# A change to a kernel

A Trainium2 kernel in raw Bass. Each change is traced through the code before it is run; then its result is given, and at the end why.

## The inputs

From the reference program:

~~~python
kernel_name = 'mk_seq_postln_d2_jaxref_r8_bf52e7'
~~~

The reference program's inputs, by name, type and shape:

~~~text
L0_attn_x: float32 [1, 2048, 128]
L0_attn_W_DKV: float32 [128, 32]
L0_attn_W_UK: float32 [32, 128]
L0_attn_W_UV: float32 [32, 128]
L0_attn_W_UQ: float32 [128, 128]
L0_attn_W_O: float32 [128, 128]
L0_ffn_weight_fp8: float32 [128, 128]
L0_ffn_bias: float32 [128]
L0_ffn_input_scale: float32 [1]
L0_ffn_weight_scale: float32 [1]
L1_attn_gamma: float32 [128]
L1_attn_beta: float32 [128]
L1_attn_W_proj: float32 [128, 128]
L1_attn_b_proj: float32 [128]
L1_attn_W_fc: float32 [128, 128]
L1_attn_b_fc: float32 [128]
L1_attn_W_bc: float32 [128, 128]
L1_attn_b_bc: float32 [128]
L1_attn_W_x1: float32 [128, 96]
L1_attn_b_x1: float32 [96]
L1_attn_W_dt1: float32 [64, 128]
L1_attn_b_dt1: float32 [128]
L1_attn_A_log1: float32 [128, 16]
L1_attn_D1: float32 [128]
L1_attn_W_x2: float32 [128, 96]
L1_attn_b_x2: float32 [96]
L1_attn_W_dt2: float32 [64, 128]
L1_attn_b_dt2: float32 [128]
L1_attn_A_log2: float32 [128, 16]
L1_attn_D2: float32 [128]
L1_ffn_Wqkv: float32 [6, 128, 3072]
L1_ffn_q_scale: float32 [6, 64]
L1_ffn_k_scale: float32 [6, 64]
L1_ffn_Wo: float32 [6, 1024, 128]
L1_ffn_ln_g: float32 [6, 128]
L1_ffn_ln_b: float32 [6, 128]
L1_ffn_W1: float32 [6, 128, 682]
L1_ffn_b1: float32 [6, 682]
L1_ffn_W2: float32 [6, 341, 128]
L1_ffn_b2: float32 [6, 128]
~~~

## The kernel

This version passes the check below. Parts that the changes do not touch are left out, as marked.

~~~python
from collections import namedtuple
import itertools
from contextlib import ExitStack
import concourse.bass as bass
from concourse import mybir
ALU = mybir.AluOpType
ACT = mybir.ActivationFunctionType
AX = mybir.AxisListType
F32 = mybir.dt.float32
BF16 = mybir.dt.bfloat16
U32 = mybir.dt.uint32
P = 128
# ... lines 13 to 15 left out
CHUNKS = T // CH
# ... lines 17 to 110 left out
AHEADS = 16
AD = P // AHEADS
LATENT = 32
PAIRS = AHEADS // 2
# ... lines 115 to 120 left out
UNITS = [4 * (b + 1) for b in range(CHUNKS)]
# ... lines 122 to 171 left out
                        pe.wait_ge(s.rest, k - 1)
                    if i == 1:
                        pe.wait_ge(s.ckept, b + 1)
                    w, x = (WQ, c.xa[:, 1 + CH * b:1 + CH * (b + 1)]) if i == 0 else (WK, CT[:, CH * b:CH * (b + 1)])
                    pe.matmul(c.ps[:, 4 + k % 2, :], w[:, :], x, start=True, stop=True).then_inc(s.proj, 1)
            for t in range(TILES):
                if t >= 8:
                    pe.wait_ge(s.vkept, t // 4 - 1)
                mm = pe.matmul(c.ps[:, 6 + (t // 4) % 2, (t % 4) * P:(t % 4 + 1) * P], CT[:, t * P:(t + 1) * P], WV[:, :],
                               start=True, stop=True)
                if t % 4 == 3:
                    mm.then_inc(s.vdone, 1)
            for b in range(CHUNKS):
                pe.matmul(c.ps[:, b, :], c.avg[:, :], c.xa[:, 1 + CH * b:1 + CH * (b + 1)], start=True, stop=True).then_inc(s.mean, 1)
        @block.scalar
        def _(act):
            for k in range(8):
                i, b = k // 4, k % 4
                act.wait_ge(s.proj, k + 1)
                act.activation(PART[:, i, 0, CH * b:CH * (b + 1)], c.ps[:, 4 + k % 2, :], ACT.Copy).then_inc(s.first, 1)
                act.wait_ge(s.rest, k + 1)
                act.activation(PART[:, i, 1, CH * b:CH * (b + 1)], REST[:, k % 2, :], ACT.Copy).then_inc(s.second, 1)
        @block.vector
        def _(dve):
            dve.memset(m.va[:, :, :, :], 1.0).then_inc(s.zeroed, 1)
            dve.wait_ge(s.zeroed, 1)
            for b in range(CHUNKS):
                dve.wait_ge(s.latent, b + 1)
                dve.tensor_copy(CT[:, CH * b:CH * (b + 1)], c.ps[0:LATENT, b, :]).then_inc(s.ckept, 1)
            def third(k):
                i, b = k // 4, k % 4
                dve.wait_ge(s.second, k + 1)
                dve.tensor_tensor(PART[:, i, 2, CH * b:CH * (b + 1)], REST[:, k % 2, :],
                                  PART[:, i, 1, CH * b:CH * (b + 1)], ALU.subtract).then_inc(s.third, 1)
            for k in range(8):
                i, b = k // 4, k % 4
                dve.wait_ge(s.first, k + 1)
                if k >= 2:
                    dve.wait_ge(s.third, k - 1)
                dve.tensor_tensor(REST[:, k % 2, :], c.ps[:, 4 + k % 2, :], PART[:, i, 0, CH * b:CH * (b + 1)],
                                  ALU.subtract).then_inc(s.rest, 1)
                if k >= 1:
                    third(k - 1)
            third(7)
            for b in range(CHUNKS):
                dve.wait_ge(s.vdone, b + 1)
                dve.tensor_copy(m.va[:, 4 * b:4 * b + 4, :, 0:AD],
                                c.ps[:, 6 + b % 2, :].rearrange("p (t h e) -> p t h e", t=4, e=AD)).then_inc(s.vkept, 1)
            for b in range(CHUNKS):
                dve.wait_ge(s.mean, b + 1)
                dve.tensor_tensor(c.xb[:, 1 + CH * b:1 + CH * (b + 1)], c.xa[:, 1 + CH * b:1 + CH * (b + 1)], c.ps[:, b, :],
                                  ALU.subtract).then_inc(s.centered, 1)
CROWS = 32 + VW
ALL_STEPS = [(p, b) for p in range(PAIRS) for b in (range(CHUNKS) if p % 2 == 0 else reversed(range(CHUNKS)))]
FIRST_UNIT = [sum(UNITS[b] for _, b in ALL_STEPS[:st]) for st in range(len(ALL_STEPS) + 1)]
ROOM = (4, 5, 7)
CAUSAL_COUNTERS = ("vs_ready p1_scored p1_maxed m_neg m_a m_b m_c m_d m_turned m_kept s_done exped attended "
                   "ctx_left ctx_turned ctx_sum ctx_done")
def after(eng, counter, count):
    if count > 0:
        eng.wait_ge(counter, count)
ALL_UNITS_AC = FIRST_UNIT[-1]
STEP_OF = [st for st, (_, b) in enumerate(ALL_STEPS) for _ in range(UNITS[b])]
PACE = ((0, 4), (1, 12), (8, 24), (20, 40), (36, 56), (100, 121), (116, 137), (180, 201), (196, 217), (260, 281),
        (276, 297), (292, 308), (304, 316), (312, 320), (320, 320))
def search_width(k):
    b = ALL_STEPS[STEP_OF[k]][1]
    i, j = (k - FIRST_UNIT[STEP_OF[k]]) // (b + 1), (k - FIRST_UNIT[STEP_OF[k]]) % (b + 1)
    return P // 2 + ((i + 1) * P if j == b else CH)
def score_width(n):
    return P + CH - max(0, n - FIRST_UNIT[STEP_OF[n]] - 4 * ALL_STEPS[STEP_OF[n]][1]) * P
SEARCHED = [0] + list(itertools.accumulate(search_width(k) for k in range(ALL_UNITS_AC)))
SCORED = [0] + list(itertools.accumulate(score_width(n) for n in range(ALL_UNITS_AC)))
def searched(n):
    for (n0, a0), (n1, a1) in zip(PACE, PACE[1:]):
        if n <= n1:
            share = (SCORED[n] - SCORED[n0]) / (SCORED[n1] - SCORED[n0])
            width = SEARCHED[a0] + share * (SEARCHED[a1] - SEARCHED[a0])
            return min(a for a in range(a0, a1 + 1) if SEARCHED[a] >= width - 1e-6)
def turned_at(st):
# ... lines 252 to 258 stand in the diff
        uses += [("p1", k) for k in range(2 * searched(n), 2 * searched(n + 1))]
        uses += [("ctx", st) for st in range(len(ALL_STEPS)) if CONTEXT_AT[st] == n]
        uses += [("max", st) for st in range(len(ALL_STEPS)) if TURN_AT[st] == n]
    uses += [("ctx", len(ALL_STEPS) - 1)]
    return {u: (ROOM[k % 3], uses[k - 3] if k >= 3 else None) for k, u in enumerate(uses)}
def causal_phase(nc, c, m, q_stack, k_stack, mask_qk, mask_kq, ahead):
    with ExitStack() as ctx:
        def sb(name, shape, dt=F32):
            return ctx.enter_context(nc.sbuf_tensor("ac_" + name, shape, dt))
        QS = sb("QS", [P, 2, T], BF16)
        KS = sb("KS", [P, 2, T], BF16)
        VS = sb("VS", [P, 2, TILES, 2 * VW])
        MQK = sb("MQK", [P, 2, P], BF16)
        MKQ = sb("MKQ", [P, 2, P], BF16)
        EYE = sb("EYE", [P, 2, P], BF16)
        PM = sb("PM", [P, 2, CHUNKS, 4, 2])
        NM = sb("NM", [P, 4, 2])
        NR = sb("NR", [P, 4, 2])
        M3 = sb("M3", [P, 4, P], BF16)
        PT = sb("PT", [P, 4, 2, CH])
        ZERO = sb("ZERO", [P, CH])
        PICK = sb("PICK", [P, CROWS])
        CX = sb("CX", [P, CH])
        LI = sb("LI", [P, 2, 4, 2])
        s = Counters(nc, ctx, "ac_", CAUSAL_COUNTERS)
        d = Counters(nc, ctx, "acd_", "stack0 stack1 masks zero")
        stack = (d.stack0, d.stack1)
        m3 = M3[:, :, :].rearrange("p t (s r) -> p t s r", s=2)
        room = room_uses()
        STEPS = range(len(ALL_STEPS))
        block = ctx.enter_context(nc.Block())
        def bank(kind, k):
            return c.ps[:, room[kind, k][0], :]
        @block.sync
        def _(sp):
            for dst, src in ((MQK, mask_qk), (MKQ, mask_kq), (EYE, c.ident_bf)):
                for h in range(2):
                    for half in range(2):
                        sp.dma_start(dst[64 * h:64 * h + 64, half, :], src[64 * half:64 * half + 64, :]).then_inc(d.masks, 16)
            for p in range(PAIRS):
                u = p % 2
                after(sp, s.ctx_done, CHUNKS * (p - 1))
                for dst, src in ((QS, q_stack), (KS, k_stack)):
                    for h in range(2):
                        sp.dma_start(dst[64 * h:64 * h + USED, u, :],
                                     src[2 * p + h:2 * p + h + 1, :, :].rearrange("h r t -> (h r) t")).then_inc(stack[u], 16)
            for early in ahead:
                load_early(sp, early)
        @block.gpsimd
        def _(pool):
            pool.memset(ZERO[:, :], 0.0)
            pool.tensor_tensor(PICK[:, :], c.ident[:, 0:CROWS], c.ident[:, 64:64 + CROWS], ALU.add)
            pool.memset(M3[:, :, :], 0.0).then_inc(d.zero, 1)
            def values(p):
                after(pool, s.ctx_done, CHUNKS * (p - 1))
                pool.tensor_copy(VS[:, p % 2, :, :], m.va[:, :, 2 * p:2 * p + 2, :].rearrange("p t h e -> p t (h e)"))\
                    .then_inc(s.vs_ready, 1)
            def maxima(st):
                pool.wait_ge(s.m_neg, st + 1)
                after(pool, s.m_turned, st)
                pool.tensor_copy(m3[:, :, :, 0], NM[:, :, :]).then_inc(s.m_a, 1)
                pool.wait_ge(s.m_a, st + 1)
                pool.tensor_tensor(NR[:, :, :], NM[:, :, :], m3[:, :, :, 0], ALU.subtract).then_inc(s.m_b, 1)
                pool.wait_ge(s.m_b, st + 1)
                pool.tensor_copy(m3[:, :, :, 1], NR[:, :, :]).then_inc(s.m_c, 1)
                pool.wait_ge(s.m_c, st + 1)
                pool.tensor_tensor(m3[:, :, :, 2], NR[:, :, :], m3[:, :, :, 1], ALU.subtract).then_inc(s.m_d, 1)
            values(0)
            for st in STEPS:
                maxima(st)
                if st % CHUNKS == 1 and st // CHUNKS + 1 < PAIRS:
                    values(st // CHUNKS + 1)
        @block.tensor
        def _(pe):
            pe.wait_ge(d.masks, 192)
            pe.wait_ge(d.zero, 1)
            def vacated(kind, k):
                before = room[kind, k][1]
                if before is not None and before[0] == "p1":
                    pe.wait_ge(s.p1_maxed, before[1] + 1)
                if before is not None and before[0] == "max":
                    pe.wait_ge(s.m_kept, before[1] + 1)
                if before is not None and before[0] == "ctx":
                    pe.wait_ge(s.ctx_done, before[1] + 1)
            def p1(first, h):
                st = STEP_OF[first]
                p, b = ALL_STEPS[st]
                u, n = p % 2, first - FIRST_UNIT[st]
                i, j = n // (b + 1), n % (b + 1)
                last = j == b
                w = (i + 1) * P if last else CH
                q0 = CH * b + P * i
                k = 2 * first + h
                rows = slice(64 * h, 64 * h + 64)
                if n == 0 and h == 0 and st % CHUNKS == 0:
                    pe.wait_ge(stack[u], (p // 2) * 64 + 64)
                vacated("p1", k)
                mm = pe.matmul(bank("p1", k)[:, 0:w], QS[64 * h:64 * h + USED, u, q0:q0 + P],
                               KS[64 * h:64 * h + USED, u, CH * j:CH * j + w], start=True, stop=not last)
                if last:
                    for half in range(2):
                        mm = pe.matmul(bank("p1", k)[:, w - P:w], EYE[rows, half, :], MQK[rows, half, :],
                                       start=False, stop=half == 1)
                mm.then_inc(s.p1_scored, 1)
            def maxima(st):
                pe.wait_ge(s.m_d, st + 1)
                vacated("max", st)
                m_bank = bank("max", st).bitcast(BF16)
                for i in range(4):
                    mm = pe.transpose(m_bank[:, i * P:(i + 1) * P], M3[:, i, :], c.ident_bf[:, :])
                mm.then_inc(s.m_turned, 1)
            def s2(st, j, h):
                p, b = ALL_STEPS[st]
                u = p % 2
                n = FIRST_UNIT[st] + j
                q0 = max(0, j - 4 * b) * P
                rows = slice(64 * h, 64 * h + 64)
                after(pe, s.exped, n - 1)
                if j == 0:
                    pe.wait_ge(s.m_kept, st + 1)
                mm = pe.matmul(c.ps[:, 2 * (n % 2) + h, q0:CH], KS[64 * h:64 * h + USED, u, P * j:P * (j + 1)],
                               QS[64 * h:64 * h + USED, u, CH * b + q0:CH * (b + 1)], start=True, stop=j < 4 * b)
                if j >= 4 * b:
                    for half in range(2):
                        mm = pe.matmul(c.ps[:, 2 * (n % 2) + h, q0:q0 + P], EYE[rows, half, :], MKQ[rows, half, :],
                                       start=False, stop=half == 1)
                mm.then_inc(s.s_done, 1)
            def attend(st, j):
                p, b = ALL_STEPS[st]
                u = p % 2
                n = FIRST_UNIT[st] + j
                pe.wait_ge(s.exped, n + 2)
                if j == 0:
                    after(pe, s.ctx_left, st)
                    if st % CHUNKS == 0:
                        pe.wait_ge(s.vs_ready, p + 1)
                    if b == 0:
                        for h in range(2):
                            pe.matmul(c.ps[64 + 32 * h:64 + 32 * h + VW, 6, :], ZERO[:, 0:VW], ZERO[:, :],
                                      start=True, stop=False, skip_group_check=True)
                for e in range(2):
                    q0 = max(0, j + e - 4 * b) * P
                    for h in range(2):
                        row = 64 * e + 32 * h
                        mm = pe.matmul(c.ps[row:row + VW, 6, q0:CH], VS[:, u, j + e, h * VW:(h + 1) * VW],
                                       PT[:, (n + e) % 4, h, q0:CH], start=(j == 0 and q0 == 0),
                                       stop=j == UNITS[b] - 2, skip_group_check=True)
                mm.then_inc(s.attended, 1)
            def turn_context(st):
                pe.wait_ge(s.ctx_left, st + 1)
                vacated("ctx", st)
                o_bank = bank("ctx", st)
                for i in range(4):
                    mm = pe.matmul(o_bank[:, i * CROWS:(i + 1) * CROWS], CX[:, i * P:(i + 1) * P],
                                   PICK[:, :], start=i == 0, stop=True, skip_group_check=True)
                mm.then_inc(s.ctx_turned, 1)
            pe.matmul(c.ps[:, 6, :], ZERO[:, 0:P], ZERO[:, :], start=True, stop=True)
            def search(first, last):
                for n in range(first, last):
                    for h in range(2):
                        p1(n, h)
            search(0, searched(0))
            maxima(0)
            for n in range(ALL_UNITS_AC):
                st = STEP_OF[n]
                p0, p2 = searched(n), searched(n + 1)
                if p0 < p2:
                    p1(p0, 0)
                s2(st, n - FIRST_UNIT[st], 1)
                s2(st, n - FIRST_UNIT[st], 0)
                if p0 < p2:
                    p1(p0, 1)
# ... lines 431 to 439 stand in the diff
            turn_context(len(STEPS) - 1)
        @block.scalar
        def _(act):
            act.wait_ge(d.zero, 1)
            def leave(st):
                act.wait_ge(s.attended, FIRST_UNIT[st + 1] // 2)
                after(act, s.ctx_turned, st)
                act.activation(CX[:, :], c.ps[:, 6, :], ACT.Copy).then_inc(s.ctx_left, 1)
            def keep_maxima(st):
                p, b = ALL_STEPS[st]
                m_bank = bank("max", st).bitcast(BF16)
                act.wait_ge(s.m_turned, st + 1)
                for h in range(2):
                    mm = act.activation(QS[64 * h:64 * h + 3, p % 2, CH * b:CH * (b + 1)], m_bank[64 * h:64 * h + 3, 0:CH], ACT.Copy)
                mm.then_inc(s.m_kept, 1)
            keep_maxima(0)
            for n in range(ALL_UNITS_AC):
                st = STEP_OF[n]
                j = n - FIRST_UNIT[st]
                q0 = max(0, j - 4 * ALL_STEPS[st][1]) * P
                act.wait_ge(s.s_done, 2 * n + 2)
# ... lines 461 to 467 stand in the diff
            leave(len(STEPS) - 1)
        @block.vector
        def _(dve):
            dve.wait_ge(d.zero, 1)
            def p1_max(st, n):
                b = ALL_STEPS[st][1]
                i, j = n // (b + 1), n % (b + 1)
                w = (i + 1) * P if j == b else CH
                for h in range(2):
                    k = 2 * (FIRST_UNIT[st] + n) + h
                    dve.wait_ge(s.p1_scored, k + 1)
                    dve.tensor_reduce(PM[:, st % 2, j, i, h:h + 1], bank("p1", k)[:, 0:w], AX.X, ALU.max,
                                      negate=True).then_inc(s.p1_maxed, 1)
                    if n == 0 and h == 0 and st >= 2:
                        lowest(st - 1)
            def lowest(st):
                b = ALL_STEPS[st][1]
                dve.wait_ge(s.p1_maxed, 2 * FIRST_UNIT[st + 1])
                after(dve, s.m_d, st)
                dve.tensor_reduce(NM[:, :, :], PM[:, st % 2, 0:b + 1, :, :].rearrange("p j i s -> p i s j"), AX.X,
                                  ALU.min).then_inc(s.m_neg, 1)
            def context(st):
                p, b = ALL_STEPS[st]
                o = bank("ctx", st)[:, 0:4 * CROWS].rearrange("p (i r) -> p i r", r=CROWS)
                dve.wait_ge(s.ctx_turned, st + 1)
                after(dve, s.ctx_done, st - 1)
                dve.reciprocal(LI[:, st % 2, :, :], o[:, :, AD::32]).then_inc(s.ctx_sum, 1)
                dve.wait_ge(s.ctx_sum, st + 1)
                for h in range(2):
                    first = p * 2 * AD + h * AD
                    mm = dve.tensor_tensor(m.ctx[:, 4 * b:4 * b + 4, first:first + AD],
                                           o[:, :, 32 * h:32 * h + AD], LI[:, st % 2, :, h:h + 1].to_broadcast([P, 4, AD]), ALU.mult)
                mm.then_inc(s.ctx_done, 1)
            def search(first, last):
                for n in range(first, last):
                    p1_max(STEP_OF[n], n - FIRST_UNIT[STEP_OF[n]])
            search(0, searched(0))
            lowest(0)
            for n in range(ALL_UNITS_AC):
                search(searched(n), searched(n + 1))
                if searched(n) < ALL_UNITS_AC == searched(n + 1):
                    lowest(STEPS[-1])
                if n in CONTEXT_AT:
                    context(CONTEXT_AT.index(n))
            context(len(STEPS) - 1)
POST_COUNTERS = ("centered w_turned w_kept w_sum o_sum bias_done set ct_turned ct_kept c_done summed squared v_done logged rooted half newton refined "
                 "x1 clipped low bits unit magic rounded q_done squared2 v2_done logged2 rooted2 left")
def quant_weights(nc, ctx, loaded, w_o, w8, bias, in_scale, w_scale):
    def sb(name, shape, dt=F32):
        return ctx.enter_context(nc.sbuf_tensor("qw_" + name, shape, dt))
    WO = sb("WO", [P, P])
    W8 = sb("W8", [P, P])
    BIAS = sb("BIAS", [P, 1])
    SI = sb("SI", [P, 1])
    SW = sb("SW", [P, 1])
    return Early((WO, W8, BIAS, SI, SW),
                 [(WO[:, :], w_o), (W8[:, :], w8), (BIAS[:, :], bias.rearrange("(p a) -> p a", a=1)),
                  (SI[:, :], in_scale.rearrange("(a b) -> a b", a=1).broadcast_to([P, 1])),
                  (SW[:, :], w_scale.rearrange("(a b) -> a b", a=1).broadcast_to([P, 1]))], loaded)
def quant_phase(nc, c, m, w):
    with ExitStack() as ctx:
        def sb(name, shape, dt=F32):
            return ctx.enter_context(nc.sbuf_tensor("qz_" + name, shape, dt))
        WO, W8, BIAS, SI, SW = w.tensors
        WOC = sb("WOC", [P, P])
        W8C = sb("W8C", [P, P])
        SUMS = sb("SUMS", [P, 2])
        MEANS = sb("MEANS", [P, 2])
        BIASC = sb("BIASC", [P, 1])
        RSI = sb("RSI", [P, 1])
        SIW = sb("SIW", [P, 1])
        CT = sb("CT", [P, CHUNKS, CH])
        SQ = sb("SQ", [P, CHUNKS, CH])
        SQ2 = sb("SQ2", [P, CHUNKS, CH])
        RS = sb("RS", [P, CHUNKS, CH])
        RS2 = sb("RS2", [P, CHUNKS, CH])
        X1 = sb("X1", [P, CHUNKS, CH])
        XQ = sb("XQ", [P, CHUNKS, CH])
        UNIT = sb("UNIT", [P, CH])
        s = Counters(nc, ctx, "qz_", POST_COUNTERS)
# ... lines 548 to 1284 left out
def local_phase(nc, c, wqkv, q_scale, k_scale, wo, ln_g, ln_b, w1, b1, w2, b2, tables):
    with ExitStack() as ctx:
# ... lines 1287 to 1499 left out
        def _(pe):
            pe.wait_ge(tables.loaded, 48)
            pe.wait_ge(d.vec, 1)
            def attend(G, n, par, g, slot, p, ffn):
                need(pe, s.pt_kept, G + 1)
                need(pe, s.ot_kept, G)
                pe.wait_ge(windows[g], n * 48 + 48)
                if ffn is not None:
                    piece_left(p, ffn)
                for i in range(2):
                    for b, v in enumerate((VA, VB)):
                        for a in range(2):
                            h = 2 * i + a
                            m = pe.matmul(ot_bank[DH * a:DH * (a + 1), i, HALF * b:HALF * (b + 1)], v[0:SPAN, slot, g, h, :],
                                          PTS[0:SPAN, par, h * P + HALF * b:h * P + HALF * (b + 1)],
                                          start=True, stop=True, skip_group_check=True)
                m.then_inc(s.attended, 1)
# ... lines 1517 to 1609 left out
            def step(k, j, g, p=None, ffn=None):
# ... lines 1611 to 1629 left out
                if within(G):
                    attend(G, n, g % 2, g, j % 2, p, ffn)
# ... lines 1632 to 1957 left out
~~~

## The check

Each version is built for the chip and then run in the instruction-level simulator with its race detector on. The run must end, and the outputs must be finite and agree with the reference within bounds. A version can fail by a data race, a semaphore race, a deadlock, NaN or inf, wrong values, a read of memory that it has not written, or a refusal by the build. The simulator fills memory that was never written with NaN and refuses most reads of bytes that still belong to an earlier tile.

## Change 1, to the kernel above

~~~diff
--- before.py
+++ after.py
@@ -252,7 +252,7 @@
     ready = min(n for n in range(ALL_UNITS_AC) if searched(n + 1) >= min(FIRST_UNIT[st + 1] + 1, ALL_UNITS_AC))
     return min(ready + 1, FIRST_UNIT[st] - 1)
 TURN_AT = [turned_at(st) for st in range(len(ALL_STEPS))]
-CONTEXT_AT = [FIRST_UNIT[st + 1] + 2 for st in range(len(ALL_STEPS))]
+CONTEXT_AT = [FIRST_UNIT[st + 1] + 3 for st in range(len(ALL_STEPS))]
 def room_uses():
     uses = [("p1", k) for k in range(2 * searched(0))] + [("max", 0)]
     for n in range(ALL_UNITS_AC):
@@ -326,7 +326,7 @@
             values(0)
             for st in STEPS:
                 maxima(st)
-                if st % CHUNKS == 1 and st // CHUNKS + 1 < PAIRS:
+                if st % CHUNKS == 2 and st // CHUNKS + 1 < PAIRS:
                     values(st // CHUNKS + 1)
         @block.tensor
         def _(pe):
@@ -431,9 +431,9 @@
                 search(p0 + 1, p2)
                 if n in CONTEXT_AT:
                     turn_context(CONTEXT_AT.index(n))
-                if n >= 2 and n % 2 == 0:
-                    before = STEP_OF[n - 2]
-                    attend(before, n - 2 - FIRST_UNIT[before])
+                if n >= 3 and n % 2 == 1:
+                    before = STEP_OF[n - 3]
+                    attend(before, n - 3 - FIRST_UNIT[before])
                 if n in TURN_AT:
                     maxima(TURN_AT.index(n))
             attend(STEP_OF[-1], UNITS[ALL_STEPS[-1][1]] - 2)
@@ -461,7 +461,7 @@
                 after(act, s.attended, n // 2 - 1)
                 act.activation(PT[:, n % 4, :, q0:CH], c.ps[:, 2 * (n % 2):2 * (n % 2) + 2, q0:CH], ACT.Exp,
                                scale=A_SCALE).then_inc(s.exped, 1)
-                if j == 0 and st >= 1:
+                if j == 1 and st >= 1:
                     leave(st - 1)
                 if n in TURN_AT:
                     keep_maxima(TURN_AT.index(n))
~~~

### Trace

1. The hunks in order.
 - `CONTEXT_AT` moves from `FIRST_UNIT[st + 1] + 2` to `+ 3`: the order of uses of PSUM banks 4, 5, 7, and the turn of `CX`.
 - Pool calls `values` at `st % CHUNKS == 2` instead of 1: `VS`, `vs_ready`.
 - PE calls `attend` at odd n for units n-3 and n-2: `PT`, bank 6, `attended`.
 - ACT calls `leave` at `j == 1`: bank 6, `CX`, `ctx_left`.

2. Numbers. `UNITS` is 4, 8, 12, 16; each pair takes 40 units, 320 in all. `FIRST_UNIT` runs 0, 4, 12, 24, 40, 56, 68, 76, 80, ..., 308, 316, 320. Every entry is a multiple of 4.

3. Is every unit attended once? n=3 attends 0 and 1, n=5 attends 2 and 3, n=319 attends 316 and 317. The trailing `attend(..., UNITS[...] - 2)` takes 318 and 319. That makes 160 increments, and as steps begin on even units no couple crosses a step.

4. Does attend read finished `PT`? `pe.wait_ge(s.exped, n + 2)` with n=0 needs 2, so units 0 and 1 are exponentiated. At loop n the count is n-1, which `after(pe, s.exped, n - 1)` in `s2` already required. The late attend adds no wait on exp(n).

5. Can ACT overwrite a `PT` slot too soon? `PT[:, n % 4]` held unit n-4. The wait `attended >= n // 2 - 1` covers couples up to n//2-2, which contains n-4. For n=4 it needs 1, supplied by PE at n=3; for n=8 it needs 3, supplied at n=7 by attend(4). For n=318 it needs 158, and PE at 317 gives the 158th. In each case PE at n-1 or before supplies it without exp(n), so there is no cycle.

6. Does `leave` meet the last attend of its step? For step 0 it runs on ACT after exp(5), and waits `attended >= 2`. PE gives that at n=5, attending 2 and 3, after `s2(5)`. In general F+1 on both sides. Its other wait, `ctx_turned >= st`, comes from F[st]+3, earlier than F[st+1]+1 even for a 4-unit step (F[st]+5).

7. Bank 6 between steps: the first attend of step 1 is at n=7, with `after(pe, s.ctx_left, st)` before the zeroing or starting matmul. `leave(0)` came at ACT n=5. At n=7 `turn_context(0)` precedes attend and waits `ctx_left >= 1`. `CX` is rewritten only after `ctx_turned`. Had the turn stayed at +2, it would still follow the leave; at +3 there is a whole unit of margin.

8. Do the lists stay in range? Step 30 turns at 316+3=319, the last iteration. Step 31 gives 323, outside the loop, and is served by the trailing `turn_context` and `context`, with `room_uses` appending `("ctx", last)` once. Adjacent entries differ by at least 4, so `index(n)` is unique.

9. Does the rotation of banks 4, 5, 7 still match PE order? PE issues p1, then context, then maxima at each n; `room_uses` lists p1, ctx, max, and is recomputed from the new `CONTEXT_AT`. `vacated` waits by kind on the use three places back. DVE runs search(n) then context(n), the same order. A p1 after a ctx waits `ctx_done`, whose DVE work needs the turn and scores that PE issues earlier and, where a `lowest` comes before it on DVE, Pool's `m_d`. A `m_kept` wait points to a turn at an earlier n, where ACT needs attends no later than that n.

10. Does Pool block in `values`? After maxima(4q+2) it waits `ctx_done >= 4q`, given at F[4q]+3. The next job, maxima(4q+3), is wanted when search passes F[4q+4]. `PACE` leads by about 20 units, so that is near F[4q]+20; for q=1, near n=60 against 43. DVE `lowest(4q+3)` needs only maxima(4q+2). The consumer of `vs_ready` is at F[4q+4]+3, far later. `VS` slot p%2 was last read by pair p-2, covered by the same wait.

11. End of the search: the last scores come at n=311, with context(29) now also at 311 on both PE and DVE. `lowest(31)` precedes it on DVE and needs `m_d >= 31`, from maxima(30), whose inputs are already searched. Step 31's turn at 312 then waits for Pool without needing anything later on PE.

12. QS and KS refill waits the same `ctx_done`, due at F+3, while the first p1 of the new pair is near F+19. Counters and shapes are otherwise unaltered. The riskiest access is ACT's read of bank 6 in the moved `leave`; it is closed by `act.wait_ge(s.attended, FIRST_UNIT[st + 1] // 2)` before and `after(pe, s.ctx_left, st)` behind. Lines around `turned_at` are partly absent, but its printed return keeps turns before their steps. The forecast is a pass.

Verdict before the run: it passes the check (chance of passing: 92 in 100).

### Result

The version passed the check. It also gave the right result on a Trainium2 chip.

## Why change 1 passed

A near version deadlocked:

~~~text
DeadlockException: Deadlock detected!
simulate(): machine quiescent with 10 timeline(s) still parked — deadlock:
  Core 0: PL waits for DVE, DVE waits for PE, PE waits for PL.
  Core 0: PL is stuck at I-610 (TensorCopy, kernel.py:314): ac_ctx_done (Sem119) is 15 and must be >= 16. DVE I-7680 (TensorTensor, kernel.py:498) would add 1, but comes 5 instructions after I-7672, where DVE is stuck; 16 more instructions would add to it.
  Core 0: DVE is stuck at I-7672 (TensorReduce, kernel.py:479): ac_p1_scored (Sem104) is 370 and must be >= 371. PE I-3374 (Matmult, kernel.py:356) would add 1, but comes 5 instructions after I-3368, where PE is stuck; 269 more instructions would add to it.
[cut]
~~~

From that version to this one:

~~~diff
--- before.py
+++ after.py
@@ -327,5 +327,5 @@
             for st in STEPS:
                 maxima(st)
-                if st % CHUNKS == 1 and st // CHUNKS + 1 < PAIRS:
+                if st % CHUNKS == 2 and st // CHUNKS + 1 < PAIRS:
                     values(st // CHUNKS + 1)
         @block.tensor
~~~

The tight place is Pool's in-order stream. `values(p)` waits for `CHUNKS * (p - 1)` contexts, and every later `maxima` queues behind it. With `CONTEXT_AT` at `+ 3`, context(15) is due at n = 160 + 3 = 163.

In the near version `st % CHUNKS == 1` put `values(5)` after maxima(17) and before maxima(18). The message shows Pool there: `ac_ctx_done` is 15 and must be 16. Step 18's maxima are wanted when the search passes unit 184, about 21 units ahead under `PACE`, so near n = 162 to 164. PE most likely stood in `pe.wait_ge(s.m_d, st + 1)` for step 18; the message says only that PE waits for PL. DVE lacked score 371 (unit 185, h = 0), which PE issues after its stuck instruction, and context(15) comes later on DVE. That closes PL, DVE, PE.

`if st % CHUNKS == 2` issues maxima(18) first. The next Pool job, maxima(19), is wanted only when the search passes unit 200, near n = 180, well after 163. The rule, from the code and the message: an in-order engine must not wait for work that lies behind a peer's wait on that engine's own next job.

The trace in hindsight. The forecast was right. Step 10 decided it: `values` waits `ctx_done >= 4q`, given at F[4q]+3, and maxima(4q+3) is wanted near F[4q]+20. For q = 4 that is 163 against about 180. Step 11 has two false numbers, without effect on the verdict: `SCORED` and `SEARCHED` give searched(310) = 320, so the last scores come at n = 309 and step 31 turns at 310, not 311 and 312. `lowest(31)` still precedes context(29) at 311 on DVE. Step 12 is wrong that lines around `turned_at` are absent. The other steps hold. Step 12 named the moved `leave` as the riskiest access, whereas the near run shows the Pool order to be the fragile place; the trace never tested the old `== 1` beside `+ 3`. The result settles the doubts on bank rotation, `PT` slots and the end of the search. Steps 10 and 12 used approximate search leads. The kernel above prints `turned_at` whole (lines 251 to 253), and its return supports step 12's claim that turns stay before their steps.

To carry over. When a context or release point is delayed in a pipelined kernel, check each in-order engine that waits for it: the next job queued behind that wait must not be needed by a peer before the release. Test the steps whose lead is shortest.
